# A change to a kernel

A Trainium2 kernel in raw Bass. Each change is traced through the code before it is run; then its result is given, and at the end why.

## The inputs

From the reference program:

~~~python
kernel_name = 'mk_conv_preact_d2_conv_nhwc512_r2_d96499'
~~~

The reference program's inputs, by name, type and shape:

~~~text
x: float32 [8, 48, 48, 256]
L0_conv_W_in: float32 [256, 1024]
L0_conv_conv_k: float32 [3, 3, 1, 512]
L0_conv_W_xproj: float32 [512, 40]
L0_conv_W_dt: float32 [8, 512]
L0_conv_b_dt: float32 [512]
L0_conv_A_log: float32 [16]
L0_conv_Dskip: float32 [512]
L0_conv_W_dtN: float32 [512, 16]
L0_conv_b_dtN: float32 [16]
L0_conv_ln_g: float32 [512]
L0_conv_ln_b: float32 [512]
L0_conv_W_out: float32 [512, 256]
L0_conv_b_out: float32 [256]
L1_conv_W: float32 [256, 256]
L1_conv_b: float32 [256]
~~~

## The kernel

This version passes the check below. Parts that the changes do not touch are left out, as marked.

~~~python
import itertools
from contextlib import ExitStack
import concourse.bass as bass
from concourse import mybir
F32 = mybir.dt.float32
BF16 = mybir.dt.bfloat16
ALU = mybir.AluOpType
ACT = mybir.ActivationFunctionType
B, H, W, C = 8, 48, 48, 256
D, NS, RANK = 512, 16, 8
GROUP = 8
P = 128
CH, DC = C // P, D // P
ROWS = 8
T = ROWS * W
K = H // ROWS
NT = T // P
HW = H * W
HALO = (ROWS + 2) * W
WP = W + 2
TAPS = 3
LN_EPS = GN_EPS = 1e-5
C_ROW = NS
DT_ROW = 2 * NS
XP_ROWS = DT_ROW + RANK
NWORK = 2
NHT = NT
PIECE = 4
NPIECE = NS // PIECE
BSLOTS = 3
NCOPY = 12
NCS = 1 + NS - NCOPY
PRE, PRE2, POST, L1, TIN, GN1 = "pre", "pre2", "post", "l1", "tin", "gn1"
L1_SLOTS = {1: ((0, 9),), 2: ((1, 1), (2, 9)), 3: ((3, 1), (4, 9)), 4: ((5, 1),)}
L1_AT = {kc: k for k, taken in L1_SLOTS.items() for kc, _ in taken}
TO_STEP = {1: 4, 9: 13}
TIN_CHUNKS = {2: (0, 1), 3: (2, 3), 4: (4, 5)}
TIN_STEPS = (6, 8)
Q = 32
NQ = P // Q
STEPS = NQ * 3
NBT = T * DC // 512
Y_LAG = 1
NTD = NT - 1
OWN = (8, 10, 11,)
NWT = NS - len(OWN)
CUT = 1024
FAR = 1e30
LEAST = 1e-28
STEP_GROUPS = {
# ... lines 51 to 68 left out
    for kc, a in L1_SLOTS.get(k, ()):
# ... lines 70 to 74 left out
        kc = TIN_CHUNKS[k][TIN_STEPS.index(s)]
# ... lines 76 to 98 left out
def following(b, k):
    return (b, k + 1) if k < K - 1 else (b + 1, 0)
# ... lines 101 to 114 left out
TURNS = bank_turns()
def turn(b, k, name):
    back = 0
    while k < 0:
        k, back = k + K, back + 1
    if isinstance(b, int):
        return TURNS.get((b - back, k, name))
    known = {i: TURNS[i - back, k, name] for i in range(1, B - 1) if (i - back, k, name) in TURNS}
    bank, last = known[B - 2]
    growth = last - known[B - 3][1]
    assert all(known[i] == (bank, last - (B - 2 - i) * growth) for i in known)
    assert last - (B - 3) * growth >= 0
    return bank, b * growth + (last - (B - 2) * growth)
def vssm_lif_kernel(nc, x, w_in, conv_k, w_xproj, w_dt, b_dt, a_log, dskip, w_dtn, b_dtn, ln_g, ln_b,
                    w_out, b_out, w1, b1, out):
    ctx = ExitStack()
    with ctx:
        def sb(name, shape, dt=F32):
            return ctx.enter_context(nc.sbuf_tensor(name, shape, dt))
        def sem(name):
            return ctx.enter_context(nc.semaphore(name))
# ... lines 136 to 154 left out
        w1t = sb("w1t", [P, CH, C])
        w1s = sb("w1s", [P, CH, C])
        b1c = sb("b1c", [P, CH])
        b1s = sb("b1s", [P, CH])
        half_neg = sb("half_neg", [P, 4])
        far = sb("far", [P, DC])
        img = sb("img", [P, 2, CH, HW])
        volt = sb("volt", [P, CH, HW])
# ... lines 163 to 173 left out
        st = sb("st", [P, 3, DC, T])
        a0 = sb("a0", [P, DC, NS])
        carry = sb("carry", [P, DC, NS])
        cs = sb("cs", [P, DC, NS])
        y = sb("y", [P, 2, NT, D])
        zs = xb
        ob = sb("ob", [P, CH, T])
# ... lines 181 to 188 left out
        gn_mv = [sb(f"gn_mv{w}", [P, CH, 2]) for w in range(2)]
        gn_mu = [sb(f"gn_mu{w}", [P, CH]) for w in range(2)]
        gn_dm = [sb(f"gn_dm{w}", [P, CH]) for w in range(2)]
        gn_sq = [sb(f"gn_sq{w}", [P, CH]) for w in range(2)]
        gn_dv = [sb(f"gn_dv{w}", [P, CH]) for w in range(2)]
        gn_ve = [sb(f"gn_ve{w}", [P, CH]) for w in range(2)]
        gn_rs = [sb(f"gn_rs{w}", [P, CH]) for w in range(2)]
        gn_mr = [sb(f"gn_mr{w}", [P, CH]) for w in range(2)]
        gn_nb = [sb(f"gn_nb{w}", [P, CH]) for w in range(2)]
        decay = ctx.enter_context(nc.psum_tensor("decay", [P, DC, T], F32))
        ht = ctx.enter_context(nc.psum_tensor("ht", [P, NHT, 512], F32))
        work = ctx.enter_context(nc.psum_tensor("work", [P, NWORK, 512], F32))
        brow = nc.dram_tensor("brow", [NS, T], F32).ap()
# ... lines 202 to 208 left out
        emptied = [sem(f"work_bank{i}_emptied") for i in range(NWORK)]
# ... lines 210 to 212 left out
        s_gdv = [sem(f"gn{w}_by_dve") for w in range(2)]
# ... lines 214 to 224 left out
        s_u = sem("scan_input_ready")
        s_scan0 = sem("first_scan_parts_done")
        s_scan = sem("scans_done")
# ... lines 228 to 232 left out
        s_carry = sem("carry_saved")
        s_cs = sem("carry_decayed")
# ... lines 235 to 237 left out
        s_yn = sem("y_normed")
        s_yz = sem("y_gated")
        s_w1s = sem("w1_scaled")
        s_volt = sem("membrane_steps")
        s_spike = sem("spikes_added")
        s_out = sem("out_tile_stored")
        s_edge = sem("xn_edge_zeroed")
        s_hold = {e: sem(f"{e}_wait_held") for e in ("pool", "act", "dve", "sp", "pe")}
        block = ctx.enter_context(nc.Block())
        def need(eng, s, value):
            if not isinstance(value, int) or value > 0:
                eng.wait_ge(s, value)
        def hold(name, eng, b):
            if not isinstance(b, int):
                eng.sem_inc(s_hold[name], 1)
        def await_filled(eng, b, k, name):
            at = turn(b, k, name)
            if at is not None:
                eng.wait_ge(filled[at[0]], at[1] + 1)
                return at[0]
        def await_emptied(eng, b, k, name):
            at = turn(b, k, name)
            if at is not None:
                eng.wait_ge(emptied[at[0]], at[1] + 1)
        def claim(pe, b, k, name):
            i, before = turn(b, k, name)
            need(pe, emptied[i], before)
            return i
        def piece_slot(k, p):
            return (NPIECE * k + p) % BSLOTS
        def piece_turn(b, k, p):
            return b * (NPIECE * K // BSLOTS) + (NPIECE * k + p) // BSLOTS
        def flat(v):
            return v.rearrange("p c t -> p (c t)")
        def weighings(q, n):
            return q * NWT + sum(m not in OWN for m in range(n))
        def img_par(b, d=0):
            return (b + d + 2) % 2
        def walk(eng, iteration):
            for k in range(2, K):
                iteration(-1, k)
            for k in range(K):
                iteration(0, k)
            with eng.Fori(1, B - 1, 1) as b:
                for k in range(K):
                    iteration(b, k)
            for k in range(K):
                iteration(B - 1, k)
            for k in range(L1_AT[K - 1] + 1):
                iteration(B, k)
# ... lines 288 to 291 left out
            def load(dst, src):
                sp.dma_start(dst, src, allow_slow_non_contiguous=True).then_inc(s_w, 16)
            def load_x(b, kc, d):
                before = {0: 4 - K, 1: 2, 2: 2, 3: 3, 4: 3, 5: 4}[kc]
                await_filled(sp, b, before, f"ti{(kc - 1) % K}_1")
                sp.dma_start(xin[:, :, :], x_v[b + d, kc].rearrange("(m p) c -> p m c", p=P)).then_inc(s_xin, 16)
# ... lines 298 to 316 left out
            def store(b, kc):
                await_emptied(sp, b, L1_AT[kc], f"to{kc}_1")
                sp.dma_start(out_v[b - 1, kc].rearrange("(m p) c -> p m c", p=P),
                             ot[:, :, :]).then_inc(s_out, 16)
            def copy_rows(b, k, c):
                await_emptied(sp, b, k, f"xh{c}")
                hold("sp", sp, b)
                await_filled(sp, b, k if c > 1 else k - 1, f"cv{(c - 2) % DC}")
                hold("sp", sp, b)
                for g in range(NQ):
                    for dy in range(TAPS):
                        sp.dma_start(tri[dy * Q:(dy + 1) * Q, c % 2, g, :, :],
                                     xhp[g * Q:(g + 1) * Q, c % 3, dy:dy + ROWS, :]).then_inc(s_tri[c], 16)
            def write_rows(b, k):
                q1 = b * K + k + 1
                await_emptied(sp, b, k, "dn")
                if "main" in does(b, k):
                    sp.wait_ge(s_bbc[piece_slot(k, NPIECE - 1)], 16 * (piece_turn(b, k, NPIECE - 1) + 1))
                hold("sp", sp, b)
                sp.dma_start(brow, xp[0:NS, :]).then_inc(s_brow, 16)
                sp.wait_ge(s_brow, 16 * (q1 + 1))
                hold("sp", sp, b)
            def load_piece(b, k, p):
                g = (b * K + k) * NPIECE + p
                need(sp, s_u, PIECE * (g + 1 - BSLOTS))
                hold("sp", sp, b)
                rows = brow[p * PIECE:(p + 1) * PIECE, :].rearrange("(o n) t -> o (n t)", o=1)
                i = piece_slot(k, p)
                sp.dma_start(bbc[:, i, :, :].rearrange("p n t -> p (n t)"),
                             rows.to_broadcast([P, PIECE * T])).then_inc(s_bbc[i], 16)
# ... lines 347 to 377 left out
        N_W = (1 + TAPS * TAPS + 4 + 1 + 6 + 1 + 2) * 16
        @block.gpsimd
        def _(pool):
# ... lines 381 to 383 left out
            g.memset(far[:, :], FAR)
            g.memset(xhp[:, :, :, :], 0.0)
            g.memset(volt[:, :, :], 0.0)
            g.memset(ident[:, :], 0.0)
            g.memset(group_mean[:, :], 1.0 / GROUP).then_inc(s_set_pool, 1)
            pool.wait_ge(s_set_pool, 1)
            g.affine_select(out=ident[:, :], in_=ident[:, :], compare_op=ALU.not_equal, fill=1.0, base=0,
# ... lines 391 to 408 left out
            def scale_input(w, e, b, k):
                await_emptied(pool, b, k, f"gv{w}")
                g.tensor_tensor(gn_rs[w][:, :], gn_ve[w][:, :], half_neg[:, 0:CH], ALU.pow).then_inc(s_gpl[w], 1)
                pool.wait_ge(s_gpl[w], e * 3 + 1)
                g.tensor_tensor(gn_mr[w][:, :], gn_mu[w][:, :], gn_rs[w][:, :], ALU.mult).then_inc(s_gpl[w], 1)
                pool.wait_ge(s_gpl[w], e * 3 + 2)
                hold("pool", pool, b)
                g.tensor_scalar(gn_nb[w][:, :], gn_mr[w][:, :], -1.0, 0.0, ALU.mult, ALU.add).then_inc(s_gpl[w], 1)
            def zero_edges(b, k):
                k1 = (k + 1) % K
                if k1 in (0, K - 1):
                    await_filled(pool, b, k - 1, f"z{DC - 1}")
                    hold("pool", pool, b)
                    edge = slice(0, W) if k1 == 0 else slice(HALO - W, HALO)
                    g.memset(xn[:, k1 % 3, :, edge], 0.0).then_inc(s_edge, 1)
            def scan_input(b, k, n, ahead):
                kq = (k + ahead) % K
                bq = b + (k + ahead) // K
                i = (b * K + k + ahead) * NS + n
                j = (kq * NS + n) % 3
                p = n // PIECE
                if n % PIECE == 0:
                    pool.wait_ge(s_bbc[piece_slot(kq, p)], 16 * (piece_turn(bq, kq, p) + 1))
                need(pool, s_ht, NT * (i - 2))
                if n == 0:
                    await_emptied(pool, b, k, f"cv{DC - 1}")
                kk, nn = (kq, n - 3) if n >= 3 else (kq - 1, n - 3 + NS)
                if 0 <= kk < K - 1:
                    saved(bq * (K - 1) + kk, nn)
                slot = st[:, j, :, :]
                u = g.tensor_tensor(slot, xc[:, kq % 2, :, :],
                                    bbc[:, piece_slot(kq, p), n % PIECE, :].unsqueeze(1).to_broadcast([P, DC, T]),
                                    ALU.mult)
                if kq > 0:
                    u.then_inc(s_ux, 1)
                    pool.wait_ge(s_ux, (bq * (K - 1) + kq - 1) * NS + n + 1)
                    pool.wait_ge(s_cs, (bq * (K - 1) + kq - 1) * NCS + 1 + max(0, n - NCOPY + 1))
                    g.tensor_tensor(st[:, j, :, 0], st[:, j, :, 0], cs[:, :, n], ALU.add).then_inc(s_u, 1)
                else:
                    u.then_inc(s_u, 1)
            def saved(e, n):
                if n < NCOPY:
                    pool.wait_ge(s_carry, e * NCOPY + n + 1)
                else:
                    pool.wait_ge(s_cs, e * NCS + 1 + n - NCOPY + 1)
            def save_carry(b, k, n):
                last = st[:, (k * NS + n) % 3, :, T - 1]
                pool.wait_ge(s_scan, (b * K + k) * NS + n + 1)
                if n < NCOPY:
                    hold("pool", pool, b)
                    g.tensor_copy(carry[:, :, n], last).then_inc(s_carry, 1)
                else:
                    g.tensor_tensor(cs[:, :, n], last, a0[:, :, n], ALU.mult).then_inc(s_cs, 1)
            def decay_carry(b, k):
                e = b * (K - 1) + k
                pool.wait_ge(s_a0, e + 1)
                pool.wait_ge(s_u, (b * K + k) * NS + NCOPY)
                pool.wait_ge(s_carry, (e + 1) * NCOPY)
                g.tensor_tensor(cs[:, :, 0:NCOPY], carry[:, :, 0:NCOPY], a0[:, :, 0:NCOPY], ALU.mult).then_inc(s_cs, 1)
            def accumulate_last(b, k, n, before):
                kq = (k - before) % K
                i = (b * K + k - before) * NS + n
                if n in OWN:
                    return
                if n == 0:
                    await_emptied(pool, b, k, "yi2")
                else:
                    pool.wait_ge(s_y2, i)
                pool.wait_ge(s_wt, weighings(b * K + k - before, n + 1))
                g.tensor_tensor(y[:, kq % 2, NTD, :], y[:, kq % 2, NTD, :], weighed[:, n % 2, :],
                                ALU.add).then_inc(s_y2, 1)
            def gate(b, k, c):
                p0 = (k - 1) % 2
                yg = y[:, p0, :, :].rearrange("p m d -> p (m d)").rearrange("p (c t) -> p c t", c=DC)
                await_emptied(pool, b, k, f"z{c}")
                await_emptied(pool, b, k, f"bt{((c + 1) * T - 1) // 512}")
                g.tensor_tensor(zs[:, c, :], zs[:, c, :], yg[:, c, :], ALU.mult).then_inc(s_yz, 1)
            def iteration(b, k):
                do = does(b, k)
                q0 = b * K + k - 1
                for s in range(NS):
                    if s == 12 and k == 4 and TIN in do:
                        scale_input(0, b + 1, b, k)
                    if "main" in do:
                        if s == NCOPY + 1 and k < K - 1:
                            decay_carry(b, k)
                        if s > 0 and k < K - 1:
                            save_carry(b, k, s - 1)
                        if s == 0 and k > 0:
                            save_carry(b, k - 1, NS - 1)
                    if s < NS - 1 and "main" in do:
                        scan_input(b, k, s + 1, 0)
                    if s == NS - 1 and PRE in do:
# ... lines 502 to 506 left out
                    if s == Y_LAG and POST in do:
                        pool.wait_ge(s_lnmv, (q0 + 1) * NT)
                        hold("pool", pool, b)
                        g.tensor_scalar(ln_ve[:, :], ln_mv[:, :, 1], LN_EPS, 1.0, ALU.add, ALU.mult).then_inc(s_lnp, 1)
                        pool.wait_ge(s_lnp, q0 * 4 + 1)
                        g.tensor_tensor(ln_rs[:, :], ln_ve[:, :], half_neg[:, 0:NT], ALU.pow).then_inc(s_lnp, 1)
# ... lines 513 to 517 left out
                    if s == 9 and PRE in do:
                        pool.wait_ge(s_ln, b * K + k + 2)
                        p1 = (k + 1) % 2
                        g.tensor_tensor(dt[:, p1, :, :], xb[:, :, :], dt[:, p1, :, :], ALU.add).then_inc(s_dt, 1)
                    if s == 11 and POST in do:
                        gate(b, k, 0)
# ... lines 524 to 529 left out
                    if s == 3 and k == 1 and GN1 in do:
                        await_filled(pool, b, 1 - K, "b1")
                        pool.wait_ge(s_setp, 1)
                        await_filled(pool, b, L1_AT[K - 1] - K, f"l{K - 1}_1")
                        scale_input(1, b - 1, b, k)
                        pool.wait_ge(s_gpl[1], (b - 1) * 3 + 3)
                        hold("pool", pool, b)
                        for h in range(CH):
                            last = g.tensor_scalar(w1s[:, h, :], w1t[:, h, :], gn_rs[1][:, h:h + 1], 0.0,
                                                   ALU.mult, ALU.add)
                        last.then_inc(s_w1s, 1)
            walk(pool, iteration)
        @block.scalar
        def _(act):
            a = nc.scalar
            TABLES = "natural_log_exp_and_others"
# ... lines 546 to 548 left out
            def iteration(b, k):
# ... lines 550 to 554 left out
                def bank_copy(name, dst, cols, rows=P, view=lambda v: v, func=ACT.Copy, **kw):
                    i = await_filled(act, b, k, name)
                    if name[:2] == "ti":
                        hold("act", act, b)
                    a.activation(dst, view(work[0:rows, i, 0:cols]), func, **kw).then_inc(emptied[i], 1)
                def next_decay(s):
                    n = (s + 1) % NS
                    if (main if s < NS - 1 else pre):
                        ahead = 1 if s == NS - 1 else 0
                        qn = b * K + k + ahead
                        i = qn * NS + n
                        if n == 0:
                            act.wait_ge(s_far, qn + 1)
                            if isinstance(b, int) and b == -1:
                                act.wait_ge(s_set_dve, 3)
                        for h, (lo, hi) in enumerate(((0, CUT), (CUT, DC * T))):
                            need(act, (s_scan0, s_scan)[h], i)
                            a.activation(flat(decay[:, :, :])[:, lo:hi], flat(dt[:, (k + ahead) % 2, :, :])[:, lo:hi],
                                         ACT.Exp, scale=neg_a[:, n:n + 1]).then_inc(s_dec[h], 1)
                def clear_first_column():
                    act.wait_ge(s_dt, q1 + 1)
                    await_filled(act, b, k, "dn")
                    if k < K - 1:
                        act.wait_ge(s_a0, b * (K - 1) + k + 1)
                    a.activation(dt[:, p1, :, 0], far[:, :], ACT.Copy).then_inc(s_far, 1)
                def weigh(n, before):
                    kq = (k - before) % K
                    i = (b * K + k - before) * NS + n
                    if n == 0:
                        await_emptied(act, b, k - 1, "ct")
                    if n in OWN:
                        return
                    need(act, s_y2, i - 1)
                    act.wait_ge(s_ht, NT * (i + 1))
                    a.activation(weighed[:, n % 2, :], ht[:, NTD, :], ACT.Copy,
                                 scale=ct[:, kq % 2, NTD * NS + n:NTD * NS + n + 1]).then_inc(s_wt, 1)
                def first_decay():
                    e = b * (K - 1) + k
                    act.wait_ge(s_dt, q1 + 1)
                    need(act, s_cs, e * NCS)
                    if isinstance(b, int) and b <= 0:
                        act.wait_ge(s_set_dve, 3)
                    for c in range(DC):
                        last = a.activation(a0[:, c, :], neg_a[:, :], ACT.Exp, scale=dt[:, p1, c, 0:1])
                    last.then_inc(s_a0, 1)
                def exp_and_log():
                    await_emptied(act, b, k, f"dt{DC - 1}")
                    a.activation(dt[:, p1, :, :], dt[:, p1, :, :], ACT.Exp, scale=-1.0).then_inc(s_exp, 1)
                    act.wait_ge(s_exp, q1 + 1)
                    a.activation(dt[:, p1, :, :], dt[:, p1, :, :], ACT.Ln, bias=1.0).then_inc(s_ln, 1)
                def evacuate(name, kind):
# ... lines 606 to 633 left out
                    elif name[:2] == "bt":
# ... lines 635 to 638 left out
                        for u0, u1 in zip(cuts, cuts[1:]):
                            c = u0 // T
                            last = a.activation(yg[:, u0:u1], work[:, i, u0 - lo:u1 - lo], ACT.Identity,
                                                bias=beta[:, c:c + 1], scale=gamma[:, c:c + 1])
                        last.then_inc(emptied[i], 1)
                    elif name[0] == "z":
                        c = int(name[1:])
# ... lines 646 to 653 left out
                    elif name[:2] == "ti":
                        kc, h = int(name[2]), int(name[4])
                        if not (isinstance(b, int) and b < 1):
                            act.wait_ge(s_spike, (b - 1) * K + kc + 1)
                        bank_copy(name, img[:, img_par(b, 1), h, kc * T:(kc + 1) * T], T)
                    elif name[:2] == "to":
                        kc, half = int(name[2]), int(name[4])
                        if half == 0:
                            act.wait_ge(s_out, ((b - 1) * K + kc) * 16 + 16)
                        dst = ot[:, 0:2, :] if half == 0 else ot[:, 2:3, :]
                        n = 2 if half == 0 else 1
                        bank_copy(name, dst, n * C, view=lambda v, n=n: v.rearrange("p (m c) -> p m c", m=n))
                def normalise_input():
                    bx, kx = following(*following(b, k))
                    act.wait_ge(s_gpl[0], bx * 3 + 3)
                    await_filled(act, b, k, f"z{DC - 1}")
                    hold("act", act, b)
                    lo = kx * T - W
                    r0, r1 = (W if kx == 0 else 0), (HALO - W if kx == K - 1 else HALO)
                    for h in range(CH):
                        last = a.activation(xn[:, kx % 3, h, r0:r1],
                                            img[:, img_par(b, 0 if k < K - 2 else 1), h, lo + r0:lo + r1],
                                            ACT.Identity, bias=gn_nb[0][:, h:h + 1], scale=gn_rs[0][:, h:h + 1])
                    last.then_inc(s_xn, 1)
                for s in range(NS):
# ... lines 679 to 700 left out
                    if s < Y_LAG and post:
                        weigh(NS - Y_LAG + s, 1)
                    next_decay(s)
                    for kind, name in late:
                        if kind in do:
                            evacuate(name, kind)
                    if s in (10, 11) and post:
# ... lines 708 to 710 left out
        def _(dve):
# ... lines 712 to 717 left out
            dve.wait_ge(s_setp, 1)
            v.tensor_copy(w1t[:, :, :].rearrange("p h n -> p (h n)"), ht[:, 0, :]).then_inc(s_set_dve, 1)
            dve.wait_ge(s_set_act, 1)
            dve.wait_ge(s_set_dve, 2)
            v.tensor_scalar(neg_a[:, :], neg_a[:, :], -1.0, -LEAST, ALU.mult, ALU.min).then_inc(s_set_dve, 1)
            def channel_means(w, e):
                dve.wait_ge(s_gst[w], (e + 1) * CH * K)
                hold("dve", dve, e)
                for h in range(CH):
                    v.bn_aggr(gn_mv[w][:, h, :], gn_st[w][:, h, :]).then_inc(s_gag[w], 1)
            def group_deviation(w, e, b, k):
                i = await_filled(dve, b, k, f"gm{w}")
                v.tensor_copy(gn_mu[w][:, :], work[:, i, 0:CH]).then_inc(emptied[i], 1)
                await_emptied(dve, b, k, f"gm{w}")
                v.tensor_tensor(gn_dm[w][:, :], gn_mv[w][:, :, 0], gn_mu[w][:, :], ALU.subtract).then_inc(s_gdv[w], 1)
                dve.wait_ge(s_gdv[w], e * 3 + 1)
                v.tensor_tensor(gn_sq[w][:, :], gn_dm[w][:, :], gn_dm[w][:, :], ALU.mult).then_inc(s_gdv[w], 1)
                dve.wait_ge(s_gdv[w], e * 3 + 2)
                v.tensor_tensor(gn_dv[w][:, :], gn_sq[w][:, :], gn_mv[w][:, :, 1], ALU.add).then_inc(s_gdv[w], 1)
            def group_variance(w, b, k):
                i = await_filled(dve, b, k, f"gv{w}")
                v.tensor_scalar(gn_ve[w][:, :], work[:, i, 0:CH], GN_EPS, None, ALU.add).then_inc(emptied[i], 1)
            def half_charge(b, k, kc, h):
                cols = slice(kc * T, (kc + 1) * T)
                if h == 0:
                    if kc == 0:
                        await_emptied(dve, b, 1, "b1")
                    await_filled(dve, b, L1_AT[kc - 1] if kc > 0 else L1_AT[K - 1] - K, f"to{(kc - 1) % K}_1")
                i = await_filled(dve, b, k, f"l{kc}_{h}")
                v.scalar_tensor_tensor(out=ob[:, h, :], in0=work[:, i, 0:T], scalar=b1s[:, h:h + 1],
                                       in1=volt[:, h, cols], op0=ALU.add, op1=ALU.subtract).then_inc(emptied[i], 1)
            def charge(b, k, kc):
                cols = slice(kc * T, (kc + 1) * T)
                for h in range(CH):
                    await_emptied(dve, b, k, f"l{kc}_{h}")
                v.scalar_tensor_tensor(out=volt[:, :, cols], in0=ob[:, :, :], scalar=0.5,
                                       in1=volt[:, :, cols], op0=ALU.mult, op1=ALU.add).then_inc(s_volt, 1)
            def fire(b, k, kc):
                il = (b - 1) * K + kc
                cols = slice(kc * T, (kc + 1) * T)
                dve.wait_ge(s_volt, il * 2 + 1)
                v.scalar_tensor_tensor(out=ob[:, :, :], in0=volt[:, :, cols], scalar=1.0,
                                       in1=img[:, img_par(b, -1), :, cols], op0=ALU.is_ge,
                                       op1=ALU.add).then_inc(s_spike, 1)
                v.scalar_tensor_tensor(out=volt[:, :, cols], in0=volt[:, :, cols], scalar=1.0,
                                       in1=volt[:, :, cols], op0=ALU.is_lt, op1=ALU.mult).then_inc(s_volt, 1)
            def accumulate(b, k, n, before, m):
                kq = (k - before) % K
                q = b * K + k - before
                i = q * NS + n
                dve.wait_ge(s_ht, 3 * i + m + 1)
                if n == 0:
                    if m == 0:
                        await_emptied(dve, b, k - 1, "ct")
                        hold("dve", dve, b)
                    await_emptied(dve, b, k - 1, f"yi{m}")
                else:
                    dve.wait_ge(s_y, NTD * (i - 1) + m + 1)
                v.scalar_tensor_tensor(out=y[:, kq % 2, m, :], in0=ht[:, m, :],
                                       scalar=ct[:, kq % 2, m * NS + n:m * NS + n + 1],
                                       in1=y[:, kq % 2, m, :], op0=ALU.mult, op1=ALU.add).then_inc(s_y, 1)
            def accumulate_last(b, k, n):
                i = (b * K + k) * NS + n
                dve.wait_ge(s_ht, NT * (i + 1))
                dve.wait_ge(s_y2, i)
                v.scalar_tensor_tensor(out=y[:, k % 2, NTD, :], in0=ht[:, NTD, :],
                                       scalar=ct[:, k % 2, NTD * NS + n:NTD * NS + n + 1],
                                       in1=y[:, k % 2, NTD, :], op0=ALU.mult, op1=ALU.add).then_inc(s_y2, 1)
            def scan(b, k, n, h):
                i = (b * K + k) * NS + n
                lo, hi = ((0, CUT), (CUT, DC * T))[h]
                state = flat(st[:, (k * NS + n) % 3, :, :])
                dve.wait_ge(s_dec[h], i + 1)
                if h == 0:
                    dve.wait_ge(s_u, i + 1)
                else:
                    dve.wait_ge(s_scan0, i + 1)
                v.tensor_tensor_scan(state[:, lo:hi], flat(decay[:, :, :])[:, lo:hi], state[:, lo:hi],
                                     0.0 if h == 0 else state[:, lo - 1:lo], ALU.mult,
                                     ALU.add).then_inc((s_scan0, s_scan)[h], 1)
            def iteration(b, k):
                do = does(b, k)
# ... lines 800 to 803 left out
                for s in range(NS):
                    for h in range(2):
                        if main:
                            scan(b, k, s, h)
                        if s >= Y_LAG and main:
                            accumulate(b, k, s - Y_LAG, 0, h)
                        if s < Y_LAG and post:
                            accumulate(b, k, NS - Y_LAG + s, 1, h)
# ... lines 812 to 828 left out
                    if s in (13, 15) and post:
                        h = (s - 13) // 2
                        jw = await_filled(dve, b, k, f"wo{h}")
                        xs = img[:, img_par(b, -1 if k == 0 else 0), h, (k - 1) % K * T:((k - 1) % K + 1) * T]
                        v.scalar_tensor_tensor(out=xs, in0=work[:, jw, 0:T], scalar=bo[:, h:h + 1],
                                               in1=xs, op0=ALU.add, op1=ALU.add).then_inc(emptied[jw], 1)
                    if s in (14, 15) and post:
                        h, kc = s - 14, (k - 1) % K
                        await_emptied(dve, b, k, f"wo{h}")
                        hold("dve", dve, b)
                        v.bn_stats(gn_st[1][:, h, kc * 6:kc * 6 + 6],
                                   img[:, img_par(b, -1 if k == 0 else 0), h, kc * T:(kc + 1) * T]).then_inc(s_gst[1], 1)
                    if L1 in do:
                        for kc, a in L1_SLOTS.get(k, ()):
                            if s in (a, a + 1):
                                half_charge(b, k, kc, s - a)
                            if s == a + 1:
                                charge(b, k, kc)
                            if s == a + 2:
                                fire(b, k, kc)
                    if TIN in do and k in TIN_CHUNKS and s - 1 in TIN_STEPS:
                        kc = TIN_CHUNKS[k][TIN_STEPS.index(s - 1)]
                        for h in range(CH):
                            await_emptied(dve, b, k, f"ti{kc}_{h}")
                            hold("dve", dve, b)
                            v.bn_stats(gn_st[0][:, h, kc * 6:kc * 6 + 6],
                                       img[:, img_par(b, 1), h, kc * T:(kc + 1) * T]).then_inc(s_gst[0], 1)
                    if k == 4 and TIN in do:
                        if s == 9:
# ... lines 858 to 862 left out
                    if k == 1 and GN1 in do:
# ... lines 864 to 868 left out
                            group_variance(1, b, k)
                        if s == 4:
                            jw = await_filled(dve, b, k, "b1")
                            v.tensor_tensor(b1s[:, :], work[:, jw, 0:CH], b1c[:, :], ALU.add).then_inc(emptied[jw], 1)
            walk(dve, iteration)
        @block.tensor
        def _(pe):
# ... lines 876 to 885 left out
            def conv(b, k, c, i):
                pe.wait_ge(s_tri[c], (b * K + k + 2) * STEPS * 16)
                hold("pe", pe, b)
                for dx in range(TAPS):
                    for g in range(NQ):
                        last = t.matmul(work[g * Q:(g + 1) * Q, i, 0:T].rearrange("p (r w) -> p r w", w=W),
                                        conv_w[:, c * NQ + g, dx, :], tri[:, c % 2, g, :, dx:dx + W],
                                        start=dx == 0, stop=dx == TAPS - 1)
                return last
            def iteration(b, k):
# ... lines 896 to 918 left out
                for s in range(NS):
                    early, dve, late = groups(k, s)
                    for kind, name in early + [("states", "")] + dve + late:
# ... lines 922 to 993 left out
                        elif name[0] == "l":
                            kc, h = int(name[1]), int(name[3])
                            pe.wait_ge(s_w1s, b)
                            for hi in range(CH):
                                last = t.matmul(work[:, i, 0:T], w1s[:, hi, h * P:(h + 1) * P],
                                                img[:, img_par(b, -1), hi, kc * T:(kc + 1) * T],
                                                start=hi == 0, stop=hi == CH - 1)
                        elif name[:2] == "to":
                            kc, half = int(name[2]), int(name[4])
                            pe.wait_ge(s_spike, (b - 1) * K + kc + 1)
                            for m in ((0, 1) if half == 0 else (2,)):
                                for h in range(CH):
                                    o = (m - 2 * half) * C + h * P
# ... lines 1007 to 1019 left out
                        elif name[:2] == "gv":
                            w = int(name[2])
                            e = b + 1 if w == 0 else b - 1
                            pe.wait_ge(s_gdv[w], e * 3 + 3)
                            last = t.matmul(work[:, i, 0:CH], group_mean[:, :], gn_dv[w][:, :], start=True, stop=True)
                        last.then_inc(filled[i], 1)
            walk(pe, iteration)
_INS = ['x', 'L0_conv_W_in', 'L0_conv_conv_k', 'L0_conv_W_xproj', 'L0_conv_W_dt', 'L0_conv_b_dt', 'L0_conv_A_log',
        'L0_conv_Dskip', 'L0_conv_W_dtN', 'L0_conv_b_dtN', 'L0_conv_ln_g', 'L0_conv_ln_b', 'L0_conv_W_out',
        'L0_conv_b_out', 'L1_conv_W', 'L1_conv_b']
_OUTS = [((B, H, W, C), 'float32')]
def kernel(**inputs):
# ... lines 1032 to 1037 left out
    for name in _INS:
        a = _np.ascontiguousarray(inputs[name])
        arrays[f"in_{name}_dram"] = a
        args.append(nc.dram_tensor(f"in_{name}_dram", a.shape, _mybir.dt.from_np(a.dtype), kind="ExternalInput").ap())
    for i, (shape, dtype) in enumerate(_OUTS):
        dt = _mybir.dt.from_np(_np.dtype(dtype))
        args.append(nc.dram_tensor(f"out_{i}_dram", shape, dt, kind="ExternalOutput").ap())
# ... lines 1045 to 1049 left out
~~~

## The check

Each version is built for the chip and then run in the instruction-level simulator with its race detector on. The run must end, and the outputs must be finite and agree with the reference within bounds. A version can fail by a data race, a semaphore race, a deadlock, NaN or inf, wrong values, a read of memory that it has not written, or a refusal by the build. The simulator fills memory that was never written with NaN and refuses most reads of bytes that still belong to an earlier tile.

## Change 1, to the kernel above

~~~diff
--- before.py
+++ after.py
@@ -29,7 +29,6 @@
 NPIECE = NS // PIECE
 BSLOTS = 3
 NCOPY = 12
-NCS = 1 + NS - NCOPY
 PRE, PRE2, POST, L1, TIN, GN1 = "pre", "pre2", "post", "l1", "tin", "gn1"
 L1_SLOTS = {1: ((0, 9),), 2: ((1, 1), (2, 9)), 3: ((3, 1), (4, 9)), 4: ((5, 1),)}
 L1_AT = {kc: k for k, taken in L1_SLOTS.items() for kc, _ in taken}
@@ -156,6 +155,8 @@
         w1s = sb("w1s", [P, CH, C])
         b1c = sb("b1c", [P, CH])
         b1s = sb("b1s", [P, CH])
+        b1cs = sb("b1cs", [P, CH])
+        units = sb("units", [P, 2])
         half_neg = sb("half_neg", [P, 4])
         far = sb("far", [P, DC])
         img = sb("img", [P, 2, CH, HW])
@@ -238,6 +239,8 @@
         s_yn = sem("y_normed")
         s_yz = sem("y_gated")
         s_w1s = sem("w1_scaled")
+        s_unit = sem("membrane_unit_doubled")
+        s_kept = sem("membrane_copied")
         s_volt = sem("membrane_steps")
         s_spike = sem("spikes_added")
         s_out = sem("out_tile_stored")
@@ -384,6 +387,8 @@
             g.memset(far[:, :], FAR)
             g.memset(xhp[:, :, :, :], 0.0)
             g.memset(volt[:, :, :], 0.0)
+            g.memset(units[:, 0:1], 0.5)
+            g.memset(units[:, 1:2], 1.0)
             g.memset(ident[:, :], 0.0)
             g.memset(group_mean[:, :], 1.0 / GROUP).then_inc(s_set_pool, 1)
             pool.wait_ge(s_set_pool, 1)
@@ -434,7 +439,7 @@
                     await_emptied(pool, b, k, f"cv{DC - 1}")
                 kk, nn = (kq, n - 3) if n >= 3 else (kq - 1, n - 3 + NS)
                 if 0 <= kk < K - 1:
-                    saved(bq * (K - 1) + kk, nn)
+                    pool.wait_ge(s_carry, (bq * (K - 1) + kk) * NS + nn + 1)
                 slot = st[:, j, :, :]
                 u = g.tensor_tensor(slot, xc[:, kq % 2, :, :],
                                     bbc[:, piece_slot(kq, p), n % PIECE, :].unsqueeze(1).to_broadcast([P, DC, T]),
@@ -442,29 +447,19 @@
                 if kq > 0:
                     u.then_inc(s_ux, 1)
                     pool.wait_ge(s_ux, (bq * (K - 1) + kq - 1) * NS + n + 1)
-                    pool.wait_ge(s_cs, (bq * (K - 1) + kq - 1) * NCS + 1 + max(0, n - NCOPY + 1))
+                    pool.wait_ge(s_cs, (bq * (K - 1) + kq - 1) * 2 + (1 if n < NCOPY else 2))
                     g.tensor_tensor(st[:, j, :, 0], st[:, j, :, 0], cs[:, :, n], ALU.add).then_inc(s_u, 1)
                 else:
                     u.then_inc(s_u, 1)
-            def saved(e, n):
-                if n < NCOPY:
-                    pool.wait_ge(s_carry, e * NCOPY + n + 1)
-                else:
-                    pool.wait_ge(s_cs, e * NCS + 1 + n - NCOPY + 1)
-            def save_carry(b, k, n):
-                last = st[:, (k * NS + n) % 3, :, T - 1]
-                pool.wait_ge(s_scan, (b * K + k) * NS + n + 1)
-                if n < NCOPY:
-                    hold("pool", pool, b)
-                    g.tensor_copy(carry[:, :, n], last).then_inc(s_carry, 1)
-                else:
-                    g.tensor_tensor(cs[:, :, n], last, a0[:, :, n], ALU.mult).then_inc(s_cs, 1)
-            def decay_carry(b, k):
-                e = b * (K - 1) + k
+            def decay_carry(b, k, e, lo, hi):
                 pool.wait_ge(s_a0, e + 1)
-                pool.wait_ge(s_u, (b * K + k) * NS + NCOPY)
-                pool.wait_ge(s_carry, (e + 1) * NCOPY)
-                g.tensor_tensor(cs[:, :, 0:NCOPY], carry[:, :, 0:NCOPY], a0[:, :, 0:NCOPY], ALU.mult).then_inc(s_cs, 1)
+                pool.wait_ge(s_carry, e * NS + hi)
+                if lo == 0:
+                    pool.wait_ge(s_u, (b * K + k) * NS + NCOPY)
+                elif k > 1:
+                    pool.wait_ge(s_u, (b * K + k) * NS)
+                hold("pool", pool, b)
+                g.tensor_tensor(cs[:, :, lo:hi], carry[:, :, lo:hi], a0[:, :, lo:hi], ALU.mult).then_inc(s_cs, 1)
             def accumulate_last(b, k, n, before):
                 kq = (k - before) % K
                 i = (b * K + k - before) * NS + n
@@ -491,11 +486,9 @@
                         scale_input(0, b + 1, b, k)
                     if "main" in do:
                         if s == NCOPY + 1 and k < K - 1:
-                            decay_carry(b, k)
-                        if s > 0 and k < K - 1:
-                            save_carry(b, k, s - 1)
-                        if s == 0 and k > 0:
-                            save_carry(b, k - 1, NS - 1)
+                            decay_carry(b, k, b * (K - 1) + k, 0, NCOPY)
+                        if s == 2 and k > 0:
+                            decay_carry(b, k, b * (K - 1) + k - 1, NCOPY, NS)
                     if s < NS - 1 and "main" in do:
                         scan_input(b, k, s + 1, 0)
                     if s == NS - 1 and PRE in do:
@@ -531,12 +524,15 @@
                         await_filled(pool, b, 1 - K, "b1")
                         pool.wait_ge(s_setp, 1)
                         await_filled(pool, b, L1_AT[K - 1] - K, f"l{K - 1}_1")
+                        g.tensor_scalar(units[:, :], units[:, :], 2.0, 1.0, ALU.mult, ALU.mult).then_inc(s_unit, 1)
                         scale_input(1, b - 1, b, k)
+                        pool.wait_ge(s_unit, b)
                         pool.wait_ge(s_gpl[1], (b - 1) * 3 + 3)
                         hold("pool", pool, b)
+                        g.tensor_scalar(b1cs[:, :], b1c[:, :], units[:, 0:1], 1.0, ALU.mult, ALU.mult)
                         for h in range(CH):
-                            last = g.tensor_scalar(w1s[:, h, :], w1t[:, h, :], gn_rs[1][:, h:h + 1], 0.0,
-                                                   ALU.mult, ALU.add)
+                            last = g.tensor_scalar(w1s[:, h, :], w1t[:, h, :], gn_rs[1][:, h:h + 1], units[:, 0:1],
+                                                   ALU.mult, ALU.mult)
                         last.then_inc(s_w1s, 1)
             walk(pool, iteration)
         @block.scalar
@@ -577,6 +573,12 @@
                     if k < K - 1:
                         act.wait_ge(s_a0, b * (K - 1) + k + 1)
                     a.activation(dt[:, p1, :, 0], far[:, :], ACT.Copy).then_inc(s_far, 1)
+                def save_carry(n):
+                    e = b * (K - 1) + k
+                    act.wait_ge(s_scan, (b * K + k) * NS + n + 1)
+                    need(act, s_cs, (e - 1) * 2 + (1 if n < NCOPY else 2))
+                    hold("act", act, b)
+                    a.activation(carry[:, :, n], st[:, (k * NS + n) % 3, :, T - 1], ACT.Copy).then_inc(s_carry, 1)
                 def weigh(n, before):
                     kq = (k - before) % K
                     i = (b * K + k - before) * NS + n
@@ -591,7 +593,7 @@
                 def first_decay():
                     e = b * (K - 1) + k
                     act.wait_ge(s_dt, q1 + 1)
-                    need(act, s_cs, e * NCS)
+                    need(act, s_cs, e * 2)
                     if isinstance(b, int) and b <= 0:
                         act.wait_ge(s_set_dve, 3)
                     for c in range(DC):
@@ -654,7 +656,7 @@
                     elif name[:2] == "ti":
                         kc, h = int(name[2]), int(name[4])
                         if not (isinstance(b, int) and b < 1):
-                            act.wait_ge(s_spike, (b - 1) * K + kc + 1)
+                            act.wait_ge(s_spike, ((b - 1) * K + kc + 1) * CH)
                         bank_copy(name, img[:, img_par(b, 1), h, kc * T:(kc + 1) * T], T)
                     elif name[:2] == "to":
                         kc, half = int(name[2]), int(name[4])
@@ -663,6 +665,11 @@
                         dst = ot[:, 0:2, :] if half == 0 else ot[:, 2:3, :]
                         n = 2 if half == 0 else 1
                         bank_copy(name, dst, n * C, view=lambda v, n=n: v.rearrange("p (m c) -> p m c", m=n))
+                def copy_membrane(kc, h):
+                    act.wait_ge(s_volt, ((b - 1) * K + kc) * CH + h + 1)
+                    hold("act", act, b)
+                    i = turn(b, k, f"l{kc}_{h}")[0]
+                    a.activation(volt[:, h, kc * T:(kc + 1) * T], work[:, i, 0:T], ACT.Copy).then_inc(s_kept, 1)
                 def normalise_input():
                     bx, kx = following(*following(b, k))
                     act.wait_ge(s_gpl[0], bx * 3 + 3)
@@ -701,6 +708,11 @@
                     if s < Y_LAG and post:
                         weigh(NS - Y_LAG + s, 1)
                     next_decay(s)
+                    if main and k < K - 1:
+                        save_carry(s)
+                    for kc, a0_step in (L1_SLOTS.get(k, ()) if L1 in do else ()):
+                        if s in (a0_step, a0_step + 1):
+                            copy_membrane(kc, s - a0_step)
                     for kind, name in late:
                         if kind in do:
                             evacuate(name, kind)
@@ -727,40 +739,38 @@
                     v.bn_aggr(gn_mv[w][:, h, :], gn_st[w][:, h, :]).then_inc(s_gag[w], 1)
             def group_deviation(w, e, b, k):
                 i = await_filled(dve, b, k, f"gm{w}")
-                v.tensor_copy(gn_mu[w][:, :], work[:, i, 0:CH]).then_inc(emptied[i], 1)
-                await_emptied(dve, b, k, f"gm{w}")
-                v.tensor_tensor(gn_dm[w][:, :], gn_mv[w][:, :, 0], gn_mu[w][:, :], ALU.subtract).then_inc(s_gdv[w], 1)
-                dve.wait_ge(s_gdv[w], e * 3 + 1)
-                v.tensor_tensor(gn_sq[w][:, :], gn_dm[w][:, :], gn_dm[w][:, :], ALU.mult).then_inc(s_gdv[w], 1)
-                dve.wait_ge(s_gdv[w], e * 3 + 2)
-                v.tensor_tensor(gn_dv[w][:, :], gn_sq[w][:, :], gn_mv[w][:, :, 1], ALU.add).then_inc(s_gdv[w], 1)
+                mean, off, square = (work[:, i, j * CH:(j + 1) * CH] for j in range(3))
+                v.tensor_copy(gn_mu[w][:, :], mean)
+                v.tensor_tensor(gn_dm[w][:, :], gn_mv[w][:, :, 0], mean, ALU.subtract).then_inc(s_gdv[w], 1)
+                v.tensor_tensor(off, gn_mv[w][:, :, 0], mean, ALU.subtract).then_inc(s_gdv[w], 1)
+                dve.wait_ge(s_gdv[w], e * 4 + 2)
+                v.tensor_tensor(square, off, gn_dm[w][:, :], ALU.mult).then_inc(s_gdv[w], 1)
+                dve.wait_ge(s_gdv[w], e * 4 + 3)
+                v.tensor_tensor(gn_dv[w][:, :], square, gn_mv[w][:, :, 1], ALU.add).then_inc(s_gdv[w], 1)
+                dve.wait_ge(s_gdv[w], e * 4 + 4)
+                dve.sem_inc(emptied[i], 1)
             def group_variance(w, b, k):
                 i = await_filled(dve, b, k, f"gv{w}")
                 v.tensor_scalar(gn_ve[w][:, :], work[:, i, 0:CH], GN_EPS, None, ALU.add).then_inc(emptied[i], 1)
-            def half_charge(b, k, kc, h):
+            def neuron(b, k, kc, h):
+                il = ((b - 1) * K + kc) * CH + h
                 cols = slice(kc * T, (kc + 1) * T)
                 if h == 0:
                     if kc == 0:
                         await_emptied(dve, b, 1, "b1")
                     await_filled(dve, b, L1_AT[kc - 1] if kc > 0 else L1_AT[K - 1] - K, f"to{(kc - 1) % K}_1")
                 i = await_filled(dve, b, k, f"l{kc}_{h}")
-                v.scalar_tensor_tensor(out=ob[:, h, :], in0=work[:, i, 0:T], scalar=b1s[:, h:h + 1],
-                                       in1=volt[:, h, cols], op0=ALU.add, op1=ALU.subtract).then_inc(emptied[i], 1)
-            def charge(b, k, kc):
-                cols = slice(kc * T, (kc + 1) * T)
-                for h in range(CH):
-                    await_emptied(dve, b, k, f"l{kc}_{h}")
-                v.scalar_tensor_tensor(out=volt[:, :, cols], in0=ob[:, :, :], scalar=0.5,
-                                       in1=volt[:, :, cols], op0=ALU.mult, op1=ALU.add).then_inc(s_volt, 1)
-            def fire(b, k, kc):
-                il = (b - 1) * K + kc
-                cols = slice(kc * T, (kc + 1) * T)
-                dve.wait_ge(s_volt, il * 2 + 1)
-                v.scalar_tensor_tensor(out=ob[:, :, :], in0=volt[:, :, cols], scalar=1.0,
-                                       in1=img[:, img_par(b, -1), :, cols], op0=ALU.is_ge,
+                now = work[:, i, 0:T]
+                v.scalar_tensor_tensor(out=now, in0=now, scalar=b1s[:, h:h + 1], in1=volt[:, h, cols],
+                                       op0=ALU.add, op1=ALU.add).then_inc(s_volt, 1)
+                dve.wait_ge(s_volt, il + 1)
+                hold("dve", dve, b)
+                v.scalar_tensor_tensor(out=ob[:, h, :], in0=now, scalar=units[:, 1:2],
+                                       in1=img[:, img_par(b, -1), h, cols], op0=ALU.is_ge,
                                        op1=ALU.add).then_inc(s_spike, 1)
-                v.scalar_tensor_tensor(out=volt[:, :, cols], in0=volt[:, :, cols], scalar=1.0,
-                                       in1=volt[:, :, cols], op0=ALU.is_lt, op1=ALU.mult).then_inc(s_volt, 1)
+                dve.wait_ge(s_kept, il + 1)
+                v.scalar_tensor_tensor(out=volt[:, h, cols], in0=now, scalar=units[:, 1:2], in1=volt[:, h, cols],
+                                       op0=ALU.is_lt, op1=ALU.mult).then_inc(emptied[i], 1)
             def accumulate(b, k, n, before, m):
                 kq = (k - before) % K
                 q = b * K + k - before
@@ -841,11 +851,7 @@
                     if L1 in do:
                         for kc, a in L1_SLOTS.get(k, ()):
                             if s in (a, a + 1):
-                                half_charge(b, k, kc, s - a)
-                            if s == a + 1:
-                                charge(b, k, kc)
-                            if s == a + 2:
-                                fire(b, k, kc)
+                                neuron(b, k, kc, s - a)
                     if TIN in do and k in TIN_CHUNKS and s - 1 in TIN_STEPS:
                         kc = TIN_CHUNKS[k][TIN_STEPS.index(s - 1)]
                         for h in range(CH):
@@ -869,7 +875,9 @@
                             group_variance(1, b, k)
                         if s == 4:
                             jw = await_filled(dve, b, k, "b1")
-                            v.tensor_tensor(b1s[:, :], work[:, jw, 0:CH], b1c[:, :], ALU.add).then_inc(emptied[jw], 1)
+                            dve.wait_ge(s_w1s, b)
+                            v.scalar_tensor_tensor(out=b1s[:, :], in0=work[:, jw, 0:CH], scalar=units[:, 0:1],
+                                                   in1=b1cs[:, :], op0=ALU.mult, op1=ALU.add).then_inc(emptied[jw], 1)
             walk(dve, iteration)
         @block.tensor
         def _(pe):
@@ -1000,7 +1008,7 @@
                                                 start=hi == 0, stop=hi == CH - 1)
                         elif name[:2] == "to":
                             kc, half = int(name[2]), int(name[4])
-                            pe.wait_ge(s_spike, (b - 1) * K + kc + 1)
+                            pe.wait_ge(s_spike, ((b - 1) * K + kc + 1) * CH)
                             for m in ((0, 1) if half == 0 else (2,)):
                                 for h in range(CH):
                                     o = (m - 2 * half) * C + h * P
@@ -1020,7 +1028,7 @@
                         elif name[:2] == "gv":
                             w = int(name[2])
                             e = b + 1 if w == 0 else b - 1
-                            pe.wait_ge(s_gdv[w], e * 3 + 3)
+                            pe.wait_ge(s_gdv[w], e * 4 + 4)
                             last = t.matmul(work[:, i, 0:CH], group_mean[:, :], gn_dv[w][:, :], start=True, stop=True)
                         last.then_inc(filled[i], 1)
             walk(pe, iteration)
~~~

### Trace

1. Hunks in order.
   - `NCS` goes.
   - New SBUF tiles `b1cs` [P,2] and `units` [P,2], new semaphores `s_unit` and `s_kept`, and two memsets of `units`.
   - Pool: `scan_input` waits change on `s_carry` (NS per e) and `s_cs` (2 per e). `save_carry` leaves Pool. `decay_carry` takes `lo, hi`, called at s=13 and at s=2 of the next k.
   - Pool GN1: doubles `units`, writes `b1cs`, scales `w1s` by `units[:, 0:1]`.
   - ACT: gains `save_carry` and `copy_membrane` (work bank to `volt`). `first_decay` waits `e * 2`. The `ti` wait on `s_spike` is times CH.
   - DVE: `group_deviation` keeps temporaries in its work bank with 4 `s_gdv` counts. `neuron` replaces three functions. `b1s` is built from `units` and `b1cs`.
   - PE: the waits on `s_spike` and `s_gdv` are rescaled.

2. Is `NCS` still used? The printed users were `scan_input`, `saved` and `first_decay`; all are rewritten or gone.

3. Carry counts. ACT `save_carry(s)` runs for k=0..4, one `s_carry` per n, so e gives e*16+1 to e*16+16. The lo call (k, s=13) waits e*16+12; the hi call (k+1, s=2) waits e*16+16. `s_cs` becomes 2e+1, then 2e+2. In `scan_input` at kq=1, b=0, e=0: n=0 to 11 wait for 1 and n=12 to 15 wait for 2. Input n=0 is made at s=15 of k=0, after lo at s=13; n=12 is made at s=11 of k=1, after hi at s=2. The counts agree.

4. Can ACT overwrite `carry` or `a0` too soon? For e=1, n=0 ACT waits (1-1)*2+1=1, lo of e=0; n=12 waits 2, hi of e=0. At e=0 the values are -1 and 0, which `need` skips. `a0` for e waits `e * 2`, both products of e-1. The hi product reads `a0` of e-1 and therefore lands before that overwrite.

5. Are `cs` columns rewritten while in use? Lo at k waits `s_u` for (b*K+k)*16+12, the inputs 0..11 of k. Hi, called at k with e for k-1, waits (b*K+k)*16 when k>1, all inputs of k-1. At k=1 the previous users belong to chunk 5 of the last image. Pool has since passed waits on scans of the current image, which consume later `s_u` values. No overlap.

6. Is the `st` slot reused before ACT copies its last column? n=3 reuses the slot of n=0 and waits `s_carry` for nn=0. n=0 reuses the slot of n=13 of the previous k. Chunk K-1 is never saved, and kk excludes it. ACT itself waits `s_scan` for i+1, counted by the second half of the scan, which follows the first through `s_scan0`.

7. Could these waits form a cycle? At step s, ACT `next_decay(s)` already needs scan s; `save_carry(s)` adds only `s_cs` of the previous chunk. Pool input n=s+1 needs the carry of s-2. `first_decay` needs `s_dt`, which Pool raises at s=9, after hi at s=2. No cycle on printed lines; the start of the ACT step loop is left out.

8. Scale of the membrane. The old form gives v' = 0.5v + 0.5(input). With V = 2^b v, V' = V + 2^(b-1) input. `units` starts at (0.5, 1.0); the doubling at b=1 gives (1, 2), at b=2 (2, 4), at b=8 (128, 256). The input scale is `units[:, 0:1]` = 2^(b-1), and the threshold `units[:, 1:2]` = 2^b. `w1s` and `b1s` both carry 2^(b-1). Powers of two add no rounding. `b1` must come from the unscaled weights; its matmul is left out, but the old sum `work + b1c`, with no `s_w1s` wait on DVE, fits that.

9. Who else reads `units` when Pool doubles it? The last reader for the previous image is `neuron(b-1, 4, 5, 1)` at k=4, s=2. The explicit wait is only that PE filled `l5_1`, which precedes that read. However, Pool has since run inputs of chunk 5, and for b<8 of chunks 0 and 1, waiting on `s_ht` or `s_carry`. These follow DVE scans queued after that neuron, and the Trainium skill's PSUM page calls VectorE's queue strict FIFO. In the tail at b=8 the inputs of (7, 5) already give the order.

10. `b1cs` has no increment of its own, but `last.then_inc(s_w1s, 1)` is later on Pool and DVE waits `s_w1s` >= b before reading it. Each Q7 core handles its own partitions in turn, so the later completion covers the earlier write. `units` is read as a Pool scalar after `pool.wait_ge(s_unit, b)`. DVE at s=4 waiting for Pool at s=3 makes no cycle: Pool needs `gv1`, emptied by DVE before s=4.

11. `group_deviation`: counts 4e+1 and 4e+2 are `gn_dm` and `off`, 4e+3 is `square`, 4e+4 is `gn_dv`. Every operation has one PSUM input, and outputs to PSUM are fp32. `sem_inc(emptied[i])` comes after the wait for 4e+4, the end of the last reader of the bank. The copy to `gn_mu` is earlier on the same FIFO, and Pool reads it after `gv` is emptied.

12. `neuron`, il=0: operation one reads `work` and `volt`, writes `work`, `s_volt`=1. ACT waits 1, copies to `volt`, `s_kept`=1. DVE waits `s_volt`>=1, writes spikes to `ob`, waits `s_kept`>=1, then reads `work` and the copy and writes `volt`, which is V'*(V'<threshold). At b=8, kc=5, h=1, il=95 and all waits are 96. `s_spike` is 2 per kc, matching `* CH` in `ti` and `to`. `ob` reuse at h=0 waits for `to{kc-1}_1`.

13. Does ACT's copy overlap DVE's spike operation in one bank? Yes: both follow `s_volt`, and nothing orders them. Both only read `now`; ACT writes `volt`, which the spike operation does not touch. The bytes therefore carry no write conflict. The Trainium skill (PSUM page) does state that on silicon two engines reading the same bank and quadrant at once collide, reads against reads included. Whether the simulator's detector counts two reads as a conflict is not shown by the code. This is the one exposed place.

14. Deadlock through two work banks: `neuron` at step a waits for ACT's copy at step a, after `next_decay(a)`, which needs scan a, queued on DVE before the neuron. ACT's late evacuations follow the copy. In the tail (b=8) `main` is false, so only `s_volt` gates it.

15. Weighing: counts, values and write-related orders all close. The riskiest new access is ACT's read of the work bank in `copy_membrane` beside DVE's spike read. Its writes are closed by `act.wait_ge(s_volt, ...)` and `dve.wait_ge(s_kept, il + 1)`, leaving only the read pair open. The forecast is a pass, with a PSUM bank conflict as the main alternative.

Verdict before the run: it passes the check (chance of passing: 60 in 100).

### Result

The version failed with a data race.

~~~text
PsumBankConflict: PSUM bank conflict (core 0): DVE READ(work) and the earlier Activation READ(work) both use PSUM bank 6, partitions 0-31, and nothing orders them: the earlier instruction is Activation instruction #818 and engine DVE is only synchronized with Activation instructions through #810.
Prior Instruction I-8012 : ACT Activation out=[dt.float32@volt_set:[[4608, 128], [1, 384]]] in=[dt.float32@work_set:[[1024, 128], [1, 384]], 0, 1, 0] func=ActivationFunctionType.Copy  update:S[membrane_copied]++1
Current Instruction I-13780 : DVE TensorScalarPtr out=[dt.float32@ob_set:[[768, 128], [1, 384]]] in=[dt.float32@work_set:[[1024, 128], [1, 384]], dt.float32@units_set+1:[[2, 128], [1, 1]], dt.float32@img_set:R[DVE_tmp_13783][[9216, 128], [1, 384]]] op0=AluOpType.is_ge reverse0=False op1=AluOpType.add reverse1=False apply_transpose=False is_tensor_scalar_addr=False is_scalar_tensor_tensor=True is_tensor_tensor_scan=False negate_second_output=False  update:S[spikes_added]++1
~~~

## Trying a fix

Step 13 found it: the message's Activation #818 is `copy_membrane` reading PSUM bank 6, partitions 0-31. The DVE instruction is the spike operation, synchronized only through #810. DVE must pass `dve.wait_ge(s_kept, il + 1)` before that read, so the wait moves up.

~~~diff
--- before.py
+++ after.py
@@ -765,9 +765,9 @@
                                        op0=ALU.add, op1=ALU.add).then_inc(s_volt, 1)
                 dve.wait_ge(s_volt, il + 1)
+                dve.wait_ge(s_kept, il + 1)
                 hold("dve", dve, b)
                 v.scalar_tensor_tensor(out=ob[:, h, :], in0=now, scalar=units[:, 1:2],
                                        in1=img[:, img_par(b, -1), h, cols], op0=ALU.is_ge,
                                        op1=ALU.add).then_inc(s_spike, 1)
-                dve.wait_ge(s_kept, il + 1)
                 v.scalar_tensor_tensor(out=volt[:, h, cols], in0=now, scalar=units[:, 1:2], in1=volt[:, h, cols],
                                        op0=ALU.is_lt, op1=ALU.mult).then_inc(emptied[i], 1)
~~~

The copy's increment now precedes both remaining DVE reads of `now`, and `s_volt` already orders the first operation before the copy. No count changes. The new risk is a cycle: ACT would have to need this spike before it copies. The printed `to` turns come at steps 4 and 13, after the copies, and the `ti` waits name chunks already fired. A fault hidden behind this one, in the scaled bias or the left-out lines, is the main remaining doubt. Chance of passing: 77 in 100.

The patched version passed the check.

The run confirms that waiting on `s_kept` before the spike read removes the conflict without bringing a deadlock; the patched version was not run on a chip. The patch cures the fault. It gives up the overlap of ACT's copy with DVE's spike read, which the bank rule forbids anyway, and keeps the rest of the change. The run tested the whole program, so it proves no other hunk by itself.

## Why change 1 failed

The rule comes from the PSUM page of the Trainium skill: two engines in one bank and quadrant must be ordered, even when both only read. Before the change `half_charge` on DVE was the sole reader of an `l` bank, and its increment of `emptied[i]` released the bank to PE. The change added ACT's `copy_membrane` as a second reader and let the same `s_volt` increment release it and DVE's spike read, with no wait between the two.

By that page a chip is harmed when the reads overlap: a collision error (status 1004) and mostly wrong read data.

The trace in hindsight. Step 13 found the exact pair and then left it undecided: "Whether the simulator's detector counts two reads as a conflict is not shown by the code." The check's text does not name a PSUM bank conflict, but the cited page was reason enough to expect a failure: it counts ScalarE-read with VectorE-read as a collision. Its remark that "The bytes therefore carry no write conflict" answers a question that the bank rule does not ask.

Step 15 then forecast a pass with "only the read pair open". An unordered pair of that kind is the failure itself. Step 12 matched the counts of `neuron` correctly, but matching counts said nothing about the order between the spike read and the copy.

The patched version leaves every count as the trace had it and moves one wait, so the order alone decided the case.

To carry over. When a change lets a second engine read a PSUM bank, require a semaphore between its read and every access by the other engine to that bank and quadrant, reads included. An increment that releases two readers does not by itself order them with each other; here the wait on `s_kept` does.
